# A change to a kernel

A Trainium2 kernel in raw Bass. Each change is traced through the code before it is run; then its result is given, and at the end why.

## The inputs

From the reference program:

~~~python
kernel_name = 'mk_prb_d1_jaxref_r2_cb913a'
_drawn_inputs = setup_inputs
def setup_inputs(seed: int=0):
    np.random.seed(seed)
    _w = jnp.asarray
    def _L0_attn_setup():
        import jax, jax.numpy as jnp
        import numpy as np
        D_EMB = 512
        D_ATTN = 512
        NUM_HEADS = 16
        HEAD_DIM = D_ATTN // NUM_HEADS
        SEQ = 1024
        BS = 2
        key = jax.random.key(seed)
        ks = jax.random.split(key, 6)
        s = 1.0 / np.sqrt(D_EMB)
        return {'x': jax.random.normal(ks[0], (BS, SEQ, D_EMB), dtype=jnp.float32), 'W_q': jax.random.uniform(ks[1], (D_ATTN, D_EMB), jnp.float32, -s, s), 'W_k': jax.random.uniform(ks[2], (D_ATTN, D_EMB), jnp.float32, -s, s), 'W_v': jax.random.uniform(ks[3], (D_ATTN, D_EMB), jnp.float32, -s, s), 'W_o': jax.random.uniform(ks[4], (D_ATTN, D_ATTN), jnp.float32, -s, s), 'b_o': jax.random.uniform(ks[5], (D_ATTN,), jnp.float32, -s, s)}
    _L0_attn_in = _L0_attn_setup()
    def _L0_ffn_setup():
        import jax, jax.numpy as jnp
        import numpy as np
        DIM = 512
        def _reference_tuple_inner(x, W_r, W_k, W_v, mu_r, mu_k):
            B, T, C = x.shape
            x_prev = jnp.concatenate([jnp.zeros((B, 1, C), x.dtype), x[:, :-1, :]], axis=1)
            xr = mu_r * x + (1.0 - mu_r) * x_prev
            xk = mu_k * x + (1.0 - mu_k) * x_prev
            r = jax.nn.sigmoid(jnp.einsum('btc,dc->btd', xr, W_r))
            k = jnp.einsum('btc,dc->btd', xk, W_k)
            k_act = jnp.square(jax.nn.relu(k))
            out = r * jnp.einsum('btc,dc->btd', k_act, W_v)
            new_state = x[:, -1, :]
            return (out, new_state)
        key = jax.random.key(seed)
        ks = jax.random.split(key, 6)
        B, T, C = (8, 1024, DIM)
        x = jax.random.normal(ks[0], (B, T, C), dtype=jnp.float32)
        s = 1.0 / np.sqrt(C)
        W_r = jax.random.uniform(ks[1], (C, C), jnp.float32, -s, s)
        W_k = jax.random.uniform(ks[2], (C, C), jnp.float32, -s, s)
        W_v = jax.random.uniform(ks[3], (C, C), jnp.float32, -s, s)
        mu_r = jax.random.uniform(ks[4], (C,), jnp.float32)
        mu_k = jax.random.uniform(ks[5], (C,), jnp.float32)
        return {'x': x, 'W_r': W_r, 'W_k': W_k, 'W_v': W_v, 'mu_r': mu_r, 'mu_k': mu_k}
    _L0_ffn_in = _L0_ffn_setup()
    _d = {'L0_attn_x': _L0_attn_in['x'], 'L0_attn_W_q': _L0_attn_in['W_q'], 'L0_attn_W_k': _L0_attn_in['W_k'], 'L0_attn_W_v': _L0_attn_in['W_v'], 'L0_attn_W_o': _L0_attn_in['W_o'], 'L0_attn_b_o': _L0_attn_in['b_o'], 'L0_ffn_W_r': _L0_ffn_in['W_r'], 'L0_ffn_W_k': _L0_ffn_in['W_k'], 'L0_ffn_W_v': _L0_ffn_in['W_v'], 'L0_ffn_mu_r': _L0_ffn_in['mu_r'], 'L0_ffn_mu_k': _L0_ffn_in['mu_k']}
    _x0 = _d['L0_attn_x']
    _d['L0_attn_x'] = jax.random.normal(jax.random.fold_in(jax.random.key(seed), 1), (4, 2048, 512), dtype=_x0.dtype)
    del _x0
    return _d
def setup_inputs(seed=0):
    import zlib
    import numpy as np
    out = dict(_drawn_inputs(seed))
    spreads = {}
    factors = {'L0_attn_W_q': 6.755, 'L0_attn_W_k': 6.449, 'L0_ffn_W_r': 3.158, 'L0_ffn_mu_r': 6.455}
    for name, (base, spread) in spreads.items():
        noise = np.random.default_rng([zlib.crc32(name.encode()), seed]).standard_normal(out[name].shape)
        drawn = base * np.exp(spread * noise) if base else spread * noise
        out[name] = jnp.asarray(drawn.astype(out[name].dtype))
    for name, factor in factors.items():
        out[name] = (out[name] * factor).astype(out[name].dtype)
    return out
~~~

## The kernel

This version passes the check below. Parts that the changes do not touch are left out, as marked.

~~~python
from contextlib import ExitStack
import concourse.bass as bass
from concourse import mybir
F32 = mybir.dt.float32
F32R = mybir.dt.float32r
BF16 = mybir.dt.bfloat16
ALU = mybir.AluOpType
ACT = mybir.ActivationFunctionType
AX_X = mybir.AxisListType.X
P = 128
B, T, D = 4, 2048, 512
H, HD = 16, 32
HG = P // HD
G = H // HG
BLK = 512
NB = T // BLK
ET = D // P
TT = BLK // P
QK_ROWS = 3 * HD
SCALE = float(HD) ** -0.5
EPS = 1e-5
MASKED = -1e30
FIRST = 1
DMA_FIRST = 16
def start_counters(eng, counters, dma_counters):
    for c in counters:
        eng.sem_inc(c, FIRST)
    for c in dma_counters:
        eng.sem_inc(c, DMA_FIRST)
def project_and_ffn(nc, x, w_t, b_o, mu_r, mu_k, q_hi, q_lo, k_hi, k_lo, v_all, part):
    NT = 2 * G + 4 * TT
    RING = 6
    Q0, K0, V0, R0, C0, F0 = 0, G, 2 * G, 2 * G + TT, 2 * G + 2 * TT, 2 * G + 3 * TT
    NS = 4
    with ExitStack() as ctx:
        def sb(name, shape, dt=F32):
            return ctx.enter_context(nc.sbuf_tensor(name, shape, dt))
        def sem(name):
            return ctx.enter_context(nc.semaphore(name))
# ... lines 40 to 57 left out
        ident = sb("ident", [P, P])
# ... lines 59 to 63 left out
        ring = [ctx.enter_context(nc.psum_tensor(f"ring{s}", [P, BLK], F32)) for s in range(RING)]
        tps = [ctx.enter_context(nc.psum_tensor(f"tps{s}", [P, BLK], F32)) for s in range(2)]
# ... lines 66 to 89 left out
        qk_done = sem("qk_split")
# ... lines 91 to 103 left out
        LAST_READER = [(qk_done, Q0, 2 * G), (v_done, V0, TT), (tanh_done, R0, TT), (relu_done, C0, TT),
# ... lines 105 to 416 left out
def attention(nc, q_hi, q_lo, k_hi, k_lo, v_all, ctx_t):
    NG = B * G
    KT = T // P
    STEPS = [TT * (j + 1) for j in range(NB)]
    S0 = [sum(STEPS[:j]) for j in range(NB)]
    NSTEP = sum(STEPS)
    NPAIR = NSTEP // 2
    NPR = 4
    NX = 3
    ENTRY = []
# ... lines 427 to 430 left out
    NENT = len(ENTRY)
    TAKEN = [sum(len(x) > 1 for x in ENTRY[:e + 1]) for e in range(NENT)]
    NTAKE = TAKEN[-1]
    AHEAD = 76
    ROWS_AHEAD = sum(len(x) == 1 for x in ENTRY[:AHEAD])
    def share_out():
        pieces = []
# ... lines 438 to 455 left out
    SHARE = share_out()
    NPIECE = len(SHARE) // NSTEP
    def entries_of(par, n, piece, last):
        for p in range(*SHARE[n * NPIECE + piece]):
            over, e = par + p // NENT, p % NENT
            if not (last and over == 2):
                yield over, e, par * NENT + p - AHEAD
    with ExitStack() as ctx:
        def sb(name, shape, dt=F32):
            return ctx.enter_context(nc.sbuf_tensor(name, shape, dt))
        def sem(name):
            return ctx.enter_context(nc.semaphore(name))
        qs = [sb(f"q_stack{s}", [P, HG, T], F32R) for s in range(2)]
        ks = [sb(f"k_stack{s}", [P, HG, T], F32R) for s in range(2)]
        vs = [sb(f"v_group{s}", [P, KT, P]) for s in range(2)]
        pr = [sb(f"probs{s}", [P, HG, BLK]) for s in range(NPR)]
        o_sb = [sb(f"o_sb{s}", [P, BLK]) for s in range(2)]
        s_sb = [sb(f"s_sb{s}", [P, BLK]) for s in range(2)]
        o_n = [sb(f"o_norm{s}", [P, BLK]) for s in range(2)]
        tri = sb("tri", [P, BLK])
        junk = [sb(f"junk{s}", [P, BLK]) for s in range(NX)]
        m_part = sb("m_part", [P, HG * TT, NB])
        m_neg = [sb(f"m_neg{s}", [P, HG * TT]) for s in range(2)]
        m_row = [sb(f"m_row{s}", [HG * TT, P], F32R) for s in range(2)]
        ident = sb("ident2", [P, P])
        ident_b = sb("ident_b", [P, P], BF16)
        tri_b = sb("tri_b", [P, P], BF16)
        ones = sb("ones", [P, HD])
        sT = [ctx.enter_context(nc.psum_tensor(f"scores_t{h}", [P, BLK], F32)) for h in range(NX)]
        mx = [ctx.enter_context(nc.psum_tensor(f"scores{s}", [P, BLK], F32)) for s in range(NX)]
        o_ps = ctx.enter_context(nc.psum_tensor("o_ps", [P, BLK], F32))
        s_ps = ctx.enter_context(nc.psum_tensor("s_ps", [P, BLK], F32))
        q_ld = [[sem(f"q_loaded{s}{j}") for j in range(NB)] for s in range(2)]
        kv_ld = [[sem(f"kv_loaded{s}{j}") for j in range(NB)] for s in range(2)]
        m_ld = [sem(f"m_loaded{j}") for j in range(NB)]
        o_st = [sem(f"o_stored{s}") for s in range(2)]
# ... lines 492 to 494 left out
        mm_done = sem("chunk_done")
        mx_freed = sem("chunk_taken")
        neg_done = sem("m_neg_ready")
        row_done = sem("m_row_ready")
        qk_done = sem("scores_t_done")
        ex_done = sem("probs_done")
        pv_done = sem("pv_done")
        pair_done = sem("pair_added")
        sm_done = sem("sum_done")
        o_cp = sem("o_copied")
        s_cp = sem("s_copied")
        rc_done = sem("recip_done")
        on_done = sem("o_norm_done")
        LINE = [(par, j, kt, S0[j] + kt) for par in range(2) for j in range(NB) for kt in range(STEPS[j])]
        ENDS = [x for x, (par, j, kt, n) in enumerate(LINE) if kt == STEPS[j] - 1]
        with nc.Block() as block:
            def load_q(sp, g, par, j):
                src = [a[bass.ds(g * P, P), j * BLK:(j + 1) * BLK].rearrange("(h d) t -> d h t", h=HG)
                       for a in (q_hi, q_hi, q_lo)]
                for c in range(3):
                    sp.dma_start(qs[par][c * HD:(c + 1) * HD, :, j * BLK:(j + 1) * BLK].bitcast(F32), src[c]
                                 ).then_inc(q_ld[par][j], 16)
            def load_kv(sp, g, par, j):
                src = [a[bass.ds(g * P, P), j * BLK:(j + 1) * BLK].rearrange("(h d) t -> d h t", h=HG)
                       for a in (k_hi, k_lo, k_hi)]
                for c in range(3):
                    sp.dma_start(ks[par][c * HD:(c + 1) * HD, :, j * BLK:(j + 1) * BLK].bitcast(F32), src[c]
                                 ).then_inc(kv_ld[par][j], 16)
                sp.dma_start(vs[par][:, j * TT:(j + 1) * TT, :],
                             v_all[bass.ds(g * T + j * BLK, BLK), :].rearrange("(t p) c -> p t c", p=P)
                             ).then_inc(kv_ld[par][j], 16)
            def store_m(sp, mg, par, j):
                u = j % 2
                sp.wait_ge(row_done, mg * NB + j + 1 + FIRST)
                for h in range(HG):
                    sp.dma_start(qs[par][QK_ROWS:QK_ROWS + 1, h, j * BLK:(j + 1) * BLK].bitcast(F32),
                                 m_row[u][h * TT:(h + 1) * TT, :].bitcast(F32)).then_inc(m_ld[j], 16)
            @block.sync
            def _(sp):
                start_counters(sp, [on_done, sm_done, row_done, ex_done, o_cp, s_cp], o_st)
# ... lines 535 to 540 left out
                for j in range(ROWS_AHEAD):
                    store_m(sp, 0, 0, j)
                def store_o(g0, u):
                    par, j = divmod(u, NB)
                    sp.wait_ge(on_done, g0 * NB + u + 1 + FIRST)
                    sp.dma_start(ctx_t[bass.ds((g0 + par) * P, P), j * BLK:(j + 1) * BLK], o_n[u % 2][:]
                                 ).then_inc(o_st[u % 2], 16)
                def body(g0, last):
                    for par in range(2):
                        g = g0 + par
                        for j in range(NB):
                            u = par * NB + j
                            if not last:
                                if j == NB - 1:
                                    for c in range(NB - 1):
                                        sp.wait_ge(pv_done, g * NSTEP + S0[j] + (c + 1) * TT)
                                        load_kv(sp, g + 2, par, c)
                            if u >= 1:
                                store_o(g0, u - 1)
                            if j < NB - ROWS_AHEAD:
                                store_m(sp, g, par, ROWS_AHEAD + j)
                            elif not (last and par == 1):
                                store_m(sp, g + 1, 1 - par, j - (NB - ROWS_AHEAD))
                            if not last:
                                sp.wait_ge(qk_done, g * (NSTEP * HG) + (S0[j] + STEPS[j]) * HG)
                                load_q(sp, g + 2, par, j)
                        if not last:
                            sp.wait_ge(pv_done, (g + 1) * NSTEP)
                            load_kv(sp, g + 2, par, NB - 1)
                    store_o(g0, 2 * NB - 1)
                with sp.Fori(0, NG // 2 - 1) as i:
                    body(2 * i, False)
                body(NG - 2, True)
                for s in range(2):
                    sp.wait_ge(o_st[s], NG * NB // 2 * 16 + DMA_FIRST)
            @block.gpsimd
            def _(pool):
                nc.gpsimd.memset(ones[:], 1.0).then_inc(cst, 1)
                nc.gpsimd.memset(ident[:], 1.0).then_inc(cst0, 1)
                nc.gpsimd.memset(tri[:], 0.0).then_inc(cst0, 1)
                nc.gpsimd.memset(ident_b[:], 1.0).then_inc(cst0, 1)
                nc.gpsimd.memset(tri_b[:], 0.0).then_inc(cst0, 1)
                pool.wait_ge(cst0, 4)
                nc.gpsimd.affine_select(out=ident_b[:], in_=ident_b[:], compare_op=ALU.is_equal, fill=0.0, base=0,
                                        pattern=[[-1, P]], channel_multiplier=1).then_inc(cst, 1)
# ... lines 586 to 589 left out
                nc.gpsimd.affine_select(out=tri[:, BLK - P:BLK], in_=tri[:, BLK - P:BLK], compare_op=ALU.is_ge,
                                        fill=MASKED, base=0, pattern=[[-1, P]], channel_multiplier=1).then_inc(cst, 1)
                pool.wait_ge(cst, 5)
                for s in range(2):
                    pool.wait_ge(one_rows, s)
                    nc.gpsimd.memset(ks[s][QK_ROWS:QK_ROWS + 1, :, :].bitcast(F32), 1.0).then_inc(one_rows, 1)
                pool.wait_ge(one_rows, 2)
                def body(g0):
                    def scale_o(u):
                        pool.wait_ge(rc_done, (g0 * NB + u + 1) * TT)
                        pool.wait_ge(o_st[u % 2], (g0 * NB + u - u % 2) * 8 + DMA_FIRST)
                        nc.gpsimd.tensor_tensor(o_n[u % 2][:], o_sb[u % 2][:], s_sb[u % 2][:], ALU.mult)\
                            .then_inc(on_done, 1)
                    for x, (par, j, kt, n) in enumerate(LINE):
                        g = g0 + par
                        if n % 2 == 1 and x < len(LINE) - 1:
                            col = max(kt - j * TT, 0) * P
                            pool.wait_ge(ex_done, g * (NSTEP * HG) + (n + 1) * HG + FIRST)
                            pool.wait_ge(pv_done, g * NSTEP + n)
                            even, odd = pr[(n - 1) % NPR], pr[n % NPR]
                            nc.gpsimd.tensor_tensor(even[:, :, col:], even[:, :, col:], odd[:, :, col:], ALU.add)\
                                .then_inc(pair_done, 1)
                        if x - 6 in ENDS:
                            scale_o(ENDS.index(x - 6))
                    scale_o(2 * NB - 1)
                with pool.Fori(0, NG // 2 - 1) as i:
                    body(2 * i)
                body(NG - 2)
            @block.scalar
            def _(act):
                def body(g0):
                    def copy_o(u):
                        par, j = divmod(u, NB)
                        act.wait_ge(on_done, g0 * NB + max(u - 1, 0) + FIRST)
                        act.wait_ge(pv_done, (g0 + par) * NSTEP + S0[j] + STEPS[j])
                        nc.scalar.activation(o_sb[u % 2][:], o_ps[:], ACT.Copy).then_inc(o_cp, 1)
                    def copy_s(u):
                        par, j = divmod(u, NB)
                        act.wait_ge(sm_done, (g0 + par) * NPAIR + (S0[j] + STEPS[j]) // 2 + FIRST)
                        nc.scalar.activation(s_sb[u % 2][:], s_ps[:], ACT.Copy).then_inc(s_cp, 1)
                    for x, (par, j, kt, n) in enumerate(LINE):
                        g = g0 + par
                        col = max(kt - j * TT, 0) * P
                        pairs = (n - NPR) // 2 + 1
                        act.wait_ge(sm_done, g * NPAIR + (pairs if pairs > 0 or par == 1 else 0) + FIRST)
                        for h in range(HG):
                            act.wait_ge(qk_done, g * (NSTEP * HG) + n * HG + h + 1)
                            nc.scalar.activation(pr[n % NPR][:, h, col:], sT[(x * HG + h) % NX][:, col:], ACT.Exp,
                                                 scale=SCALE).then_inc(ex_done, 1)
                        if x - 1 in ENDS:
                            copy_o(ENDS.index(x - 1))
                        if x - 2 in ENDS:
                            copy_s(ENDS.index(x - 2))
                    copy_o(2 * NB - 1)
                    copy_s(2 * NB - 1)
                with act.Fori(0, NG // 2 - 1) as i:
                    body(2 * i)
                body(NG - 2)
            @block.vector
            def _(dve):
                dve.wait_ge(cst, 5)
                def take(mg, e, bank, first=False):
                    dve.wait_ge(mm_done, mg * NENT + e + 1)
                    if len(ENTRY[e]) == 1:
                        j, = ENTRY[e]
                        if j >= 2:
                            dve.wait_ge(m_ld[j - 2], (mg + 1) * (HG * 16))
                        elif not first:
                            dve.wait_ge(m_ld[j + 2], mg * (HG * 16))
                        nc.vector.tensor_copy(m_row[j % 2][:], mx[bank][0:HG * TT, 0:P]).then_inc(row_done, 1)
                        return
                    j, h, r, c = ENTRY[e]
                    if (h, r, c) == (0, 0, 0) and not (first and j == 0):
                        dve.wait_ge(neg_done, mg * NB + j)
                    dst = m_part[:, h * TT + r, c:c + 1]
                    if c < j:
                        nc.vector.tensor_reduce(dst, mx[bank][:], AX_X, ALU.max).then_inc(mx_freed, 1)
                    else:
                        w = (r + 1) * P
                        dve.nop(nofuse=True)
                        nc.vector.tensor_tensor_reduce(
                            out=junk[bank][:, 0:w], in0=mx[bank][:, 0:w], in1=tri[:, BLK - w:BLK], scale=1.0,
                            scalar=MASKED, op0=ALU.add, op1=ALU.max, accum_out=dst).then_inc(mx_freed, 1)
                    if (h, r, c) == (HG - 1, TT - 1, j):
                        dve.wait_ge(mx_freed, mg * NTAKE + TAKEN[e])
                        nc.vector.tensor_reduce(m_neg[j % 2][:], m_part[:, :, 0:j + 1], AX_X, ALU.max,
                                                negate=True).then_inc(neg_done, 1)
                for e in range(AHEAD):
                    take(0, e, e % NX, first=True)
                def body(g0, last):
                    def invert(u, piece):
                        dve.wait_ge(s_cp, g0 * NB + u + 1 + FIRST)
                        s = s_sb[u % 2][:, piece * P:(piece + 1) * P]
                        nc.vector.reciprocal(s, s).then_inc(rc_done, 1)
                    for x, (par, j, kt, n) in enumerate(LINE):
                        for piece in range(NPIECE):
                            for over, e, place in entries_of(par, n, piece, last):
                                take(g0 + over, e, place % NX)
                        for piece in range(TT):
                            if x - 2 - piece in ENDS:
                                invert(ENDS.index(x - 2 - piece), piece)
                    for piece in range(TT):
                        invert(2 * NB - 1, piece)
                with dve.Fori(0, NG // 2 - 1) as i:
                    body(2 * i, False)
                body(NG - 2, True)
            @block.tensor
            def _(pe):
                pe.wait_ge(cst, 5)
                def entry(mg0, over, e, place, loads, mpar, first=False):
                    mg = mg0 + over
                    bank = mx[place % NX]
                    if place >= NX:
                        og, oe = divmod(over * NENT + e - NX, NENT)
                        if len(ENTRY[oe]) == 1:
                            pe.wait_ge(row_done, (mg0 + og) * NB + ENTRY[oe][0] + 1 + FIRST)
                        else:
                            pe.wait_ge(mx_freed, (mg0 + og) * NTAKE + TAKEN[oe])
                    elif not first:
                        pe.wait_ge(row_done, mg0 * NB + ROWS_AHEAD + FIRST)
                        pe.wait_ge(mx_freed, mg0 * NTAKE + TAKEN[AHEAD - 1])
                    if len(ENTRY[e]) == 1:
                        j, = ENTRY[e]
                        pe.wait_ge(neg_done, mg * NB + j + 1)
                        nc.tensor.transpose(bank[0:HG * TT, 0:P], m_neg[j % 2][:], ident[:]).then_inc(mm_done, 1)
                        return
                    j, h, r, c = ENTRY[e]
                    if (h, r, c) == (0, 0, 0):
                        pe.wait_ge(kv_ld[mpar][j], loads * 64)
                        pe.wait_ge(q_ld[mpar][j], loads * 48)
                    w = BLK if c < j else max((r + 1) * P, 2 * P)
                    q0 = j * BLK + r * P
                    nc.tensor.matmul(bank[:, 0:w], qs[mpar][0:QK_ROWS, h, q0:q0 + P],
                                     ks[mpar][0:QK_ROWS, h, c * BLK:c * BLK + w], start=True, stop=True)\
                        .then_inc(mm_done, 1)
                for e in range(AHEAD):
                    entry(0, 0, e, e, 1, 0, first=True)
                pe.wait_ge(one_rows, 2)
                def body(i, g0, last):
                    def scores(x, h):
                        par, j, kt, n = LINE[x]
                        q = x * HG + h
                        bank = sT[q % NX]
                        if kt == 0 and h == 0:
                            pe.wait_ge(m_ld[j], (g0 + par + 1) * (HG * 16))
                        pe.wait_ge(ex_done, g0 * (NSTEP * HG) + max(q + 1 - NX, 0) + FIRST)
                        col = min(max(kt - j * TT, 0) * P, BLK - 2 * P)
                        last = nc.tensor.matmul(bank[:, col:], ks[par][0:QK_ROWS + 1, h, kt * P:(kt + 1) * P],
                                                qs[par][0:QK_ROWS + 1, h, j * BLK + col:(j + 1) * BLK],
                                                start=True, stop=True)
                        if kt >= j * TT:
                            d = (kt - j * TT) * P
                            last = nc.tensor.matmul(bank[:, d:d + P], ident_b[:], tri_b[:], start=False, stop=True,
                                                    skip_group_check=True)
                        last.then_inc(qk_done, 1)
                    def side_by_side(dst, par, j, kt, lhs, stop):
                        col = max(kt - j * TT, 0) * P
                        for h in range(HG):
                            last = nc.tensor.matmul(dst[h * HD:(h + 1) * HD, col:], lhs[h],
                                                    pr[(S0[j] + kt) % NPR][:, h, col:], start=(kt == 0), stop=stop)
                        return last
                    def weigh(par, j, kt, n):
                        g = g0 + par
                        pe.wait_ge(ex_done, g * (NSTEP * HG) + (n + 1) * HG + FIRST)
                        if kt == 0:
                            pe.wait_ge(o_cp, g * NB + j + FIRST)
                        side_by_side(o_ps, par, j, kt, [vs[par][:, kt, h * HD:(h + 1) * HD] for h in range(HG)],
                                     kt == STEPS[j] - 1).then_inc(pv_done, 1)
                    def total(par, j, kt, n, alone=False):
                        g = g0 + par
                        if kt == 0:
                            pe.wait_ge(s_cp, g * NB + j + FIRST)
                        if not alone:
                            pe.wait_ge(pair_done, i * (2 * NPAIR - 1) + par * NPAIR + n // 2 + 1)
                        last = side_by_side(s_ps, par, j, kt, [ones[:]] * HG, kt == STEPS[j] - 2 and not alone)
                        if alone:
                            last = side_by_side(s_ps, par, j, kt + 1, [ones[:]] * HG, True)
                        last.then_inc(sm_done, 1)
                    for x, (par, j, kt, n) in enumerate(LINE):
                        def entries(piece):
                            for over, e, place in entries_of(par, n, piece, last):
                                entry(g0, over, e, place, i + 1 + over // 2, over % 2)
                        scores(x, 0)
                        entries(0)
                        scores(x, 1)
                        entries(1)
                        if x >= 1:
                            weigh(*LINE[x - 1])
                        entries(2)
                        scores(x, 2)
                        entries(3)
                        scores(x, 3)
                        entries(4)
                        if x >= 3 and x % 2 == 1:
                            total(*LINE[x - 3])
                        entries(5)
                    weigh(*LINE[-1])
                    total(*LINE[-2], alone=True)
                with pe.Fori(0, NG // 2 - 1) as i:
                    body(i, 2 * i, False)
                body(NG // 2 - 1, NG - 2, True)
def project_out(nc, ctx_t, w_o, part, out):
    NBLK = B * NB
    with ExitStack() as ctx:
        def sb(name, shape, dt=F32):
            return ctx.enter_context(nc.sbuf_tensor(name, shape, dt))
        def sem(name):
            return ctx.enter_context(nc.semaphore(name))
# ... lines 798 to 804 left out
        ps = [ctx.enter_context(nc.psum_tensor(f"out_ps{s}", [P, D], F32)) for s in range(2 * TT)]
# ... lines 806 to 815 left out
        with nc.Block() as block:
# ... lines 817 to 837 left out
            def _(act):
                act.wait_ge(w_ld, 16)
                nc.scalar.activation(w_hi[:], w_raw[:], ACT.Copy).then_inc(whi, 1)
                with act.Fori(0, B) as i:
                    for j in range(NB):
                        s = j % 2
                        n = i * NB + j
                        half = i * (NB // 2) + j // 2
                        act.wait_ge(c_ld[s], half * 16 + 16)
                        act.wait_ge(done, (i * NB + max(j - 1, 0)) * TT + FIRST)
                        nc.scalar.activation(c_hi[s][:], c_raw[s][:], ACT.Copy).then_inc(chi, 1)
                        if j >= 1:
                            act.wait_ge(added, n * TT + FIRST)
                            act.dma_start(out[bass.ds(i * T + (j - 1) * BLK, BLK), :]
                                          .rearrange("(t p) d -> p t d", p=P), res[1 - s][:]).then_inc(stored[1 - s], 16)
                    act.wait_ge(added, (i + 1) * (NB * TT) + FIRST)
                    act.dma_start(out[bass.ds(i * T + (NB - 1) * BLK, BLK), :]
                                  .rearrange("(t p) d -> p t d", p=P), res[1][:]).then_inc(stored[1], 16)
            @block.gpsimd
            def _(pool):
                with pool.Fori(0, B) as i:
                    for j in range(NB):
                        s = j % 2
                        pool.wait_ge(chi, i * NB + j + 1)
                        nc.gpsimd.tensor_tensor(c_lo[s][:], c_raw[s][:], c_hi[s][:].bitcast(F32), ALU.subtract)\
                            .then_inc(clo, 1)
            @block.vector
            def _(dve):
                dve.wait_ge(whi, 1)
                nc.vector.tensor_tensor(w_lo[:], w_raw[:], w_hi[:].bitcast(F32), ALU.subtract).then_inc(wlo, 1)
                with dve.Fori(0, B) as i:
                    for j in range(NB):
                        s = j % 2
                        n = i * NB + j
                        half = i * (NB // 2) + j // 2
                        dve.wait_ge(r_ld[s], half * 16 + 16)
                        for t in range(TT):
                            dve.wait_ge(done, n * TT + t + 1 + FIRST)
                            nc.vector.tensor_tensor(res[s][:, t, :], ps[s * TT + t][:], res[s][:, t, :], ALU.add)\
                                .then_inc(added, 1)
            @block.tensor
            def _(pe):
                pe.wait_ge(wlo, 1)
                with pe.Fori(0, B) as i:
                    for j in range(NB):
                        s = j % 2
                        n = i * NB + j
                        pe.wait_ge(clo, n + 1 + FIRST)
                        pe.wait_ge(added, (i * NB + max(j - 1, 0)) * TT + FIRST)
                        for t in range(TT):
                            pairs = [(ax[:, e, t * P:(t + 1) * P], wx[:, e, :]) for e in range(ET)
                                     for ax, wx in ((c_hi[s], w_hi), (c_hi[s], w_lo), (c_lo[s], w_hi))]
                            for k, (lhs, rhs) in enumerate(pairs):
                                last = nc.tensor.matmul(ps[s * TT + t][:], lhs, rhs, start=(k == 0),
                                                        stop=(k == len(pairs) - 1))
                            last.then_inc(done, 1)
def build_program(nc, x, w_t, w_o, b_o, mu_r, mu_k, out):
    def scratch(name, shape, dt=F32):
        return nc.dram_tensor(name, shape, dt, kind="Internal").ap()
# ... lines 897 to 903 left out
def kernel(**inputs):
# ... lines 905 to 921 left out
    h = {k: nc.dram_tensor(f"in_{k}", v.shape, _mybir.dt.from_np(v.dtype), kind="ExternalInput").ap()
         for k, v in laid.items()}
    out = nc.dram_tensor("out_0", (B * T, D), _mybir.dt.float32, kind="ExternalOutput").ap()
# ... lines 925 to 928 left out
~~~

## The check

Each version is built for the chip and then run in the instruction-level simulator with its race detector on. The run must end, and the outputs must be finite and agree with the reference within bounds. A version can fail by a data race, a semaphore race, a deadlock, NaN or inf, wrong values, a read of memory that it has not written, or a refusal by the build. The simulator fills memory that was never written with NaN and refuses most reads of bytes that still belong to an earlier tile.

## Change 1, to the kernel above

~~~diff
--- before.py
+++ after.py
@@ -455,11 +455,25 @@
         return out
     SHARE = share_out()
     NPIECE = len(SHARE) // NSTEP
-    def entries_of(par, n, piece, last):
-        for p in range(*SHARE[n * NPIECE + piece]):
-            over, e = par + p // NENT, p % NENT
-            if not (last and over == 2):
-                yield over, e, par * NENT + p - AHEAD
+    def step(x):
+        over, n = divmod(x, NSTEP)
+        j = max(j for j in range(NB) if S0[j] <= n)
+        return over, j, n - S0[j], n
+    def unit_ended(x, last):
+        over, j, kt, n = step(x)
+        return over * NB + j if x >= 0 and kt == STEPS[j] - 1 and not (last and over == 2) else None
+    PEEL = 6
+    NPAIRS = NG // 2
+    PAIR = 2 * NSTEP
+    def entries_of(x, last):
+        over, j, kt, n = step(x)
+        pieces = [[(over + p // NENT, p % NENT) for p in range(*SHARE[n * NPIECE + k])] for k in range(NPIECE)]
+        return [[x for x in piece if not (last and x[0] >= 2)] for piece in pieces]
+    def bank(place, period):
+        return place % period % NX
+    def bank_before(place, period):
+        at = place % period
+        return place - NX if at >= NX else place - at - 1 - (period - 1 - at) % NX
     with ExitStack() as ctx:
         def sb(name, shape, dt=F32):
             return ctx.enter_context(nc.sbuf_tensor(name, shape, dt))
@@ -505,8 +519,6 @@
         s_cp = sem("s_copied")
         rc_done = sem("recip_done")
         on_done = sem("o_norm_done")
-        LINE = [(par, j, kt, S0[j] + kt) for par in range(2) for j in range(NB) for kt in range(STEPS[j])]
-        ENDS = [x for x, (par, j, kt, n) in enumerate(LINE) if kt == STEPS[j] - 1]
         with nc.Block() as block:
             def load_q(sp, g, par, j):
                 src = [a[bass.ds(g * P, P), j * BLK:(j + 1) * BLK].rearrange("(h d) t -> d h t", h=HG)
@@ -525,13 +537,13 @@
                              ).then_inc(kv_ld[par][j], 16)
             def store_m(sp, mg, par, j):
                 u = j % 2
-                sp.wait_ge(row_done, mg * NB + j + 1 + FIRST)
+                sp.wait_ge(row_done, mg * NB + j + 1)
                 for h in range(HG):
                     sp.dma_start(qs[par][QK_ROWS:QK_ROWS + 1, h, j * BLK:(j + 1) * BLK].bitcast(F32),
                                  m_row[u][h * TT:(h + 1) * TT, :].bitcast(F32)).then_inc(m_ld[j], 16)
             @block.sync
             def _(sp):
-                start_counters(sp, [on_done, sm_done, row_done, ex_done, o_cp, s_cp], o_st)
+                start_counters(sp, [on_done], o_st)
                 for j in range(NB):
                     load_kv(sp, 0, 0, j)
                     load_q(sp, 0, 0, j)
@@ -568,7 +580,7 @@
                             sp.wait_ge(pv_done, (g + 1) * NSTEP)
                             load_kv(sp, g + 2, par, NB - 1)
                     store_o(g0, 2 * NB - 1)
-                with sp.Fori(0, NG // 2 - 1) as i:
+                with sp.Fori(0, NPAIRS - 1) as i:
                     body(2 * i, False)
                 body(NG - 2, True)
                 for s in range(2):
@@ -594,61 +606,64 @@
                     pool.wait_ge(one_rows, s)
                     nc.gpsimd.memset(ks[s][QK_ROWS:QK_ROWS + 1, :, :].bitcast(F32), 1.0).then_inc(one_rows, 1)
                 pool.wait_ge(one_rows, 2)
-                def body(g0):
-                    def scale_o(u):
+                def at(g0, x, last):
+                    over, j, kt, n = step(x)
+                    g = g0 + over
+                    if n % 2 == 1 and not (last and over == 2):
+                        col = max(kt - j * TT, 0) * P
+                        pool.wait_ge(ex_done, (g * NSTEP + n + 1) * HG)
+                        pool.wait_ge(pv_done, g * NSTEP + n)
+                        even, odd = pr[(x - 1) % NPR], pr[x % NPR]
+                        nc.gpsimd.tensor_tensor(even[:, :, col:], even[:, :, col:], odd[:, :, col:], ALU.add)\
+                            .then_inc(pair_done, 1)
+                    u = unit_ended(x - 6, last)
+                    if u is not None:
                         pool.wait_ge(rc_done, (g0 * NB + u + 1) * TT)
                         pool.wait_ge(o_st[u % 2], (g0 * NB + u - u % 2) * 8 + DMA_FIRST)
                         nc.gpsimd.tensor_tensor(o_n[u % 2][:], o_sb[u % 2][:], s_sb[u % 2][:], ALU.mult)\
                             .then_inc(on_done, 1)
-                    for x, (par, j, kt, n) in enumerate(LINE):
-                        g = g0 + par
-                        if n % 2 == 1 and x < len(LINE) - 1:
-                            col = max(kt - j * TT, 0) * P
-                            pool.wait_ge(ex_done, g * (NSTEP * HG) + (n + 1) * HG + FIRST)
-                            pool.wait_ge(pv_done, g * NSTEP + n)
-                            even, odd = pr[(n - 1) % NPR], pr[n % NPR]
-                            nc.gpsimd.tensor_tensor(even[:, :, col:], even[:, :, col:], odd[:, :, col:], ALU.add)\
-                                .then_inc(pair_done, 1)
-                        if x - 6 in ENDS:
-                            scale_o(ENDS.index(x - 6))
-                    scale_o(2 * NB - 1)
-                with pool.Fori(0, NG // 2 - 1) as i:
-                    body(2 * i)
-                body(NG - 2)
+                for x in range(PEEL):
+                    at(0, x, False)
+                with pool.Fori(0, NPAIRS - 1) as i:
+                    for x in range(PEEL, PAIR + PEEL):
+                        at(2 * i, x, False)
+                for x in range(PEEL, PAIR + PEEL):
+                    at(NG - 2, x, True)
             @block.scalar
             def _(act):
-                def body(g0):
-                    def copy_o(u):
-                        par, j = divmod(u, NB)
+                def at(g0, x, last):
+                    over, j, kt, n = step(x)
+                    g = g0 + over
+                    if not (last and over == 2):
+                        col = max(kt - j * TT, 0) * P
+                        if x >= NPR:
+                            act.wait_ge(sm_done, g0 * NPAIR + (x - NPR) // 2 + 1)
+                        for h in range(HG):
+                            act.wait_ge(qk_done, (g * NSTEP + n) * HG + h + 1)
+                            nc.scalar.activation(pr[x % NPR][:, h, col:], sT[bank(x * HG + h, PAIR * HG)][:, col:],
+                                                 ACT.Exp, scale=SCALE).then_inc(ex_done, 1)
+                    u = unit_ended(x - 1, last)
+                    if u is not None:
                         act.wait_ge(on_done, g0 * NB + max(u - 1, 0) + FIRST)
-                        act.wait_ge(pv_done, (g0 + par) * NSTEP + S0[j] + STEPS[j])
+                        act.wait_ge(pv_done, g0 * NSTEP + x)
                         nc.scalar.activation(o_sb[u % 2][:], o_ps[:], ACT.Copy).then_inc(o_cp, 1)
-                    def copy_s(u):
-                        par, j = divmod(u, NB)
-                        act.wait_ge(sm_done, (g0 + par) * NPAIR + (S0[j] + STEPS[j]) // 2 + FIRST)
+                    u = unit_ended(x - 2, last)
+                    if u is not None:
+                        act.wait_ge(sm_done, g0 * NPAIR + (x - 1) // 2)
                         nc.scalar.activation(s_sb[u % 2][:], s_ps[:], ACT.Copy).then_inc(s_cp, 1)
-                    for x, (par, j, kt, n) in enumerate(LINE):
-                        g = g0 + par
-                        col = max(kt - j * TT, 0) * P
-                        pairs = (n - NPR) // 2 + 1
-                        act.wait_ge(sm_done, g * NPAIR + (pairs if pairs > 0 or par == 1 else 0) + FIRST)
-                        for h in range(HG):
-                            act.wait_ge(qk_done, g * (NSTEP * HG) + n * HG + h + 1)
-                            nc.scalar.activation(pr[n % NPR][:, h, col:], sT[(x * HG + h) % NX][:, col:], ACT.Exp,
-                                                 scale=SCALE).then_inc(ex_done, 1)
-                        if x - 1 in ENDS:
-                            copy_o(ENDS.index(x - 1))
-                        if x - 2 in ENDS:
-                            copy_s(ENDS.index(x - 2))
-                    copy_o(2 * NB - 1)
-                    copy_s(2 * NB - 1)
-                with act.Fori(0, NG // 2 - 1) as i:
-                    body(2 * i)
-                body(NG - 2)
+                for x in range(PEEL):
+                    at(0, x, False)
+                with act.Fori(0, NPAIRS - 1) as i:
+                    for x in range(PEEL, PAIR + PEEL):
+                        at(2 * i, x, False)
+                for x in range(PEEL, PAIR + PEEL):
+                    at(NG - 2, x, True)
             @block.vector
             def _(dve):
                 dve.wait_ge(cst, 5)
-                def take(mg, e, bank, first=False):
+                def take(mg0, over, e, first=False):
+                    mg = mg0 + over
+                    s = bank(over * NENT + e - AHEAD, 2 * NENT)
                     dve.wait_ge(mm_done, mg * NENT + e + 1)
                     if len(ENTRY[e]) == 1:
                         j, = ENTRY[e]
@@ -656,138 +671,141 @@
                             dve.wait_ge(m_ld[j - 2], (mg + 1) * (HG * 16))
                         elif not first:
                             dve.wait_ge(m_ld[j + 2], mg * (HG * 16))
-                        nc.vector.tensor_copy(m_row[j % 2][:], mx[bank][0:HG * TT, 0:P]).then_inc(row_done, 1)
+                        nc.vector.tensor_copy(m_row[j % 2][:], mx[s][0:HG * TT, 0:P]).then_inc(row_done, 1)
                         return
                     j, h, r, c = ENTRY[e]
                     if (h, r, c) == (0, 0, 0) and not (first and j == 0):
                         dve.wait_ge(neg_done, mg * NB + j)
                     dst = m_part[:, h * TT + r, c:c + 1]
                     if c < j:
-                        nc.vector.tensor_reduce(dst, mx[bank][:], AX_X, ALU.max).then_inc(mx_freed, 1)
+                        nc.vector.tensor_reduce(dst, mx[s][:], AX_X, ALU.max).then_inc(mx_freed, 1)
                     else:
                         w = (r + 1) * P
                         dve.nop(nofuse=True)
                         nc.vector.tensor_tensor_reduce(
-                            out=junk[bank][:, 0:w], in0=mx[bank][:, 0:w], in1=tri[:, BLK - w:BLK], scale=1.0,
+                            out=junk[s][:, 0:w], in0=mx[s][:, 0:w], in1=tri[:, BLK - w:BLK], scale=1.0,
                             scalar=MASKED, op0=ALU.add, op1=ALU.max, accum_out=dst).then_inc(mx_freed, 1)
                     if (h, r, c) == (HG - 1, TT - 1, j):
                         dve.wait_ge(mx_freed, mg * NTAKE + TAKEN[e])
                         nc.vector.tensor_reduce(m_neg[j % 2][:], m_part[:, :, 0:j + 1], AX_X, ALU.max,
                                                 negate=True).then_inc(neg_done, 1)
                 for e in range(AHEAD):
-                    take(0, e, e % NX, first=True)
-                def body(g0, last):
-                    def invert(u, piece):
-                        dve.wait_ge(s_cp, g0 * NB + u + 1 + FIRST)
-                        s = s_sb[u % 2][:, piece * P:(piece + 1) * P]
-                        nc.vector.reciprocal(s, s).then_inc(rc_done, 1)
-                    for x, (par, j, kt, n) in enumerate(LINE):
-                        for piece in range(NPIECE):
-                            for over, e, place in entries_of(par, n, piece, last):
-                                take(g0 + over, e, place % NX)
-                        for piece in range(TT):
-                            if x - 2 - piece in ENDS:
-                                invert(ENDS.index(x - 2 - piece), piece)
+                    take(0, 0, e, first=True)
+                def at(g0, x, last):
+                    for piece in entries_of(x, last):
+                        for over, e in piece:
+                            take(g0, over, e)
                     for piece in range(TT):
-                        invert(2 * NB - 1, piece)
-                with dve.Fori(0, NG // 2 - 1) as i:
-                    body(2 * i, False)
-                body(NG - 2, True)
+                        u = unit_ended(x - 2 - piece, last)
+                        if u is not None:
+                            dve.wait_ge(s_cp, g0 * NB + u + 1)
+                            sums = s_sb[u % 2][:, piece * P:(piece + 1) * P]
+                            nc.vector.reciprocal(sums, sums).then_inc(rc_done, 1)
+                for x in range(PEEL):
+                    at(0, x, False)
+                with dve.Fori(0, NPAIRS - 1) as i:
+                    for x in range(PEEL, PAIR + PEEL):
+                        at(2 * i, x, False)
+                for x in range(PEEL, PAIR + PEEL):
+                    at(NG - 2, x, True)
             @block.tensor
             def _(pe):
                 pe.wait_ge(cst, 5)
-                def entry(mg0, over, e, place, loads, mpar, first=False):
-                    mg = mg0 + over
-                    bank = mx[place % NX]
-                    if place >= NX:
-                        og, oe = divmod(over * NENT + e - NX, NENT)
+                def entry(i, over, e, first=False):
+                    mpar, mg = over % 2, 2 * i + over
+                    place = over * NENT + e - AHEAD
+                    dst = mx[bank(place, 2 * NENT)]
+                    if not (first and e < NX):
+                        og, oe = divmod(bank_before(place, 2 * NENT) + AHEAD, NENT)
                         if len(ENTRY[oe]) == 1:
-                            pe.wait_ge(row_done, (mg0 + og) * NB + ENTRY[oe][0] + 1 + FIRST)
+                            pe.wait_ge(row_done, (2 * i + og) * NB + ENTRY[oe][0] + 1)
                         else:
-                            pe.wait_ge(mx_freed, (mg0 + og) * NTAKE + TAKEN[oe])
-                    elif not first:
-                        pe.wait_ge(row_done, mg0 * NB + ROWS_AHEAD + FIRST)
-                        pe.wait_ge(mx_freed, mg0 * NTAKE + TAKEN[AHEAD - 1])
+                            pe.wait_ge(mx_freed, (2 * i + og) * NTAKE + TAKEN[oe])
                     if len(ENTRY[e]) == 1:
                         j, = ENTRY[e]
                         pe.wait_ge(neg_done, mg * NB + j + 1)
-                        nc.tensor.transpose(bank[0:HG * TT, 0:P], m_neg[j % 2][:], ident[:]).then_inc(mm_done, 1)
+                        nc.tensor.transpose(dst[0:HG * TT, 0:P], m_neg[j % 2][:], ident[:]).then_inc(mm_done, 1)
                         return
                     j, h, r, c = ENTRY[e]
                     if (h, r, c) == (0, 0, 0):
-                        pe.wait_ge(kv_ld[mpar][j], loads * 64)
-                        pe.wait_ge(q_ld[mpar][j], loads * 48)
+                        pe.wait_ge(kv_ld[mpar][j], (i + over // 2 + 1) * 64)
+                        pe.wait_ge(q_ld[mpar][j], (i + over // 2 + 1) * 48)
                     w = BLK if c < j else max((r + 1) * P, 2 * P)
                     q0 = j * BLK + r * P
-                    nc.tensor.matmul(bank[:, 0:w], qs[mpar][0:QK_ROWS, h, q0:q0 + P],
+                    nc.tensor.matmul(dst[:, 0:w], qs[mpar][0:QK_ROWS, h, q0:q0 + P],
                                      ks[mpar][0:QK_ROWS, h, c * BLK:c * BLK + w], start=True, stop=True)\
                         .then_inc(mm_done, 1)
+                def scores(g0, x, h):
+                    over, j, kt, n = step(x)
+                    par = over % 2
+                    q = x * HG + h
+                    dst = sT[bank(q, PAIR * HG)]
+                    if kt == 0 and h == 0:
+                        pe.wait_ge(m_ld[j], (g0 + over + 1) * (HG * 16))
+                    if q >= NX:
+                        pe.wait_ge(ex_done, g0 * (NSTEP * HG) + bank_before(q, PAIR * HG) + 1)
+                    col = min(max(kt - j * TT, 0) * P, BLK - 2 * P)
+                    last = nc.tensor.matmul(dst[:, col:], ks[par][0:QK_ROWS + 1, h, kt * P:(kt + 1) * P],
+                                            qs[par][0:QK_ROWS + 1, h, j * BLK + col:(j + 1) * BLK],
+                                            start=True, stop=True)
+                    if kt >= j * TT:
+                        d = (kt - j * TT) * P
+                        last = nc.tensor.matmul(dst[:, d:d + P], ident_b[:], tri_b[:], start=False, stop=True,
+                                                skip_group_check=True)
+                    last.then_inc(qk_done, 1)
+                def side_by_side(dst, x, lhs):
+                    over, j, kt, n = step(x)
+                    col = max(kt - j * TT, 0) * P
+                    for h in range(HG):
+                        last = nc.tensor.matmul(dst[h * HD:(h + 1) * HD, col:], lhs[h], pr[x % NPR][:, h, col:],
+                                                start=(kt == 0), stop=(kt >= STEPS[j] - (1 if dst is o_ps else 2)))
+                    return last
+                def weigh(g0, x):
+                    over, j, kt, n = step(x)
+                    pe.wait_ge(ex_done, (g0 * NSTEP + x + 1) * HG)
+                    if kt == 0 and x > 0:
+                        pe.wait_ge(o_cp, (g0 + over) * NB + j)
+                    side_by_side(o_ps, x, [vs[over % 2][:, kt, h * HD:(h + 1) * HD] for h in range(HG)])\
+                        .then_inc(pv_done, 1)
+                def total(g0, x):
+                    over, j, kt, n = step(x)
+                    if kt == 0 and x > 0:
+                        pe.wait_ge(s_cp, (g0 + over) * NB + j)
+                    pe.wait_ge(pair_done, g0 * NPAIR + x // 2 + 1)
+                    side_by_side(s_ps, x, [ones[:]] * HG).then_inc(sm_done, 1)
+                def at(i, g0, x, last):
+                    entries = entries_of(x, last)
+                    def begin(piece):
+                        for over, e in entries[piece]:
+                            entry(i, over, e)
+                    live = not (last and x >= PAIR)
+                    if live:
+                        scores(g0, x, 0)
+                        begin(0)
+                        scores(g0, x, 1)
+                        begin(1)
+                    if x >= 1 and not (last and x > PAIR):
+                        weigh(g0, x - 1)
+                    if live:
+                        begin(2)
+                        scores(g0, x, 2)
+                        begin(3)
+                        scores(g0, x, 3)
+                        begin(4)
+                    if x >= 3 and x % 2 == 1 and not (last and x - 3 >= PAIR):
+                        total(g0, x - 3)
+                    if live:
+                        begin(5)
                 for e in range(AHEAD):
-                    entry(0, 0, e, e, 1, 0, first=True)
+                    entry(0, 0, e, first=True)
                 pe.wait_ge(one_rows, 2)
-                def body(i, g0, last):
-                    def scores(x, h):
-                        par, j, kt, n = LINE[x]
-                        q = x * HG + h
-                        bank = sT[q % NX]
-                        if kt == 0 and h == 0:
-                            pe.wait_ge(m_ld[j], (g0 + par + 1) * (HG * 16))
-                        pe.wait_ge(ex_done, g0 * (NSTEP * HG) + max(q + 1 - NX, 0) + FIRST)
-                        col = min(max(kt - j * TT, 0) * P, BLK - 2 * P)
-                        last = nc.tensor.matmul(bank[:, col:], ks[par][0:QK_ROWS + 1, h, kt * P:(kt + 1) * P],
-                                                qs[par][0:QK_ROWS + 1, h, j * BLK + col:(j + 1) * BLK],
-                                                start=True, stop=True)
-                        if kt >= j * TT:
-                            d = (kt - j * TT) * P
-                            last = nc.tensor.matmul(bank[:, d:d + P], ident_b[:], tri_b[:], start=False, stop=True,
-                                                    skip_group_check=True)
-                        last.then_inc(qk_done, 1)
-                    def side_by_side(dst, par, j, kt, lhs, stop):
-                        col = max(kt - j * TT, 0) * P
-                        for h in range(HG):
-                            last = nc.tensor.matmul(dst[h * HD:(h + 1) * HD, col:], lhs[h],
-                                                    pr[(S0[j] + kt) % NPR][:, h, col:], start=(kt == 0), stop=stop)
-                        return last
-                    def weigh(par, j, kt, n):
-                        g = g0 + par
-                        pe.wait_ge(ex_done, g * (NSTEP * HG) + (n + 1) * HG + FIRST)
-                        if kt == 0:
-                            pe.wait_ge(o_cp, g * NB + j + FIRST)
-                        side_by_side(o_ps, par, j, kt, [vs[par][:, kt, h * HD:(h + 1) * HD] for h in range(HG)],
-                                     kt == STEPS[j] - 1).then_inc(pv_done, 1)
-                    def total(par, j, kt, n, alone=False):
-                        g = g0 + par
-                        if kt == 0:
-                            pe.wait_ge(s_cp, g * NB + j + FIRST)
-                        if not alone:
-                            pe.wait_ge(pair_done, i * (2 * NPAIR - 1) + par * NPAIR + n // 2 + 1)
-                        last = side_by_side(s_ps, par, j, kt, [ones[:]] * HG, kt == STEPS[j] - 2 and not alone)
-                        if alone:
-                            last = side_by_side(s_ps, par, j, kt + 1, [ones[:]] * HG, True)
-                        last.then_inc(sm_done, 1)
-                    for x, (par, j, kt, n) in enumerate(LINE):
-                        def entries(piece):
-                            for over, e, place in entries_of(par, n, piece, last):
-                                entry(g0, over, e, place, i + 1 + over // 2, over % 2)
-                        scores(x, 0)
-                        entries(0)
-                        scores(x, 1)
-                        entries(1)
-                        if x >= 1:
-                            weigh(*LINE[x - 1])
-                        entries(2)
-                        scores(x, 2)
-                        entries(3)
-                        scores(x, 3)
-                        entries(4)
-                        if x >= 3 and x % 2 == 1:
-                            total(*LINE[x - 3])
-                        entries(5)
-                    weigh(*LINE[-1])
-                    total(*LINE[-2], alone=True)
-                with pe.Fori(0, NG // 2 - 1) as i:
-                    body(i, 2 * i, False)
-                body(NG // 2 - 1, NG - 2, True)
+                for x in range(PEEL):
+                    at(0, 0, x, False)
+                with pe.Fori(0, NPAIRS - 1) as i:
+                    for x in range(PEEL, PAIR + PEEL):
+                        at(i, 2 * i, x, False)
+                for x in range(PEEL, PAIR + PEEL):
+                    at(NPAIRS - 1, NG - 2, x, True)
 def project_out(nc, ctx_t, w_o, part, out):
     NBLK = B * NB
     with ExitStack() as ctx:
~~~

### Trace

**1. The hunks, in order.**
- Helpers: `LINE`, `ENDS` and the old `entries_of` go. `step`, `unit_ended`, `PEEL = 6`, `PAIR`, `bank` and `bank_before` come in.
- Sync: `start_counters` keeps only `on_done` and `o_st`; `row_done` waits lose `FIRST`.
- Pool, Scalar, Vector and Tensor: each `body` becomes `at(..., x, ...)`. It runs for x = 0..5 once, x = 6..85 in seven trips, and x = 6..85 with `last`.
- Touched state: banks `mx`, `sT`, `o_ps`, `s_ps`; slots `pr`, `o_sb`, `s_sb`; counters `ex_done`, `sm_done`, `row_done`, `o_cp`, `s_cp`, `pair_done`. Shapes are unchanged and there are no new buffers.

**2. Constants.** STEPS = 4, 8, 12, 16; S0 = 0, 4, 12, 24; NSTEP = 40, PAIR = 80, NPAIR = 20, NG = 16, NPAIRS = 8. With tuple entries (h, r, c<=j) and four single ones, NENT = 164 and NTAKE = 160. The list's construction is left out; the period 2*NENT = 328 rests on that count. `NPIECE` is 6 by its use, `entries(0)` to `entries(5)`.

**3. Do the removed starting values leave a wait short or zero?** Every increment of `ex_done`, `sm_done`, `row_done`, `o_cp` and `s_cp` now comes from the producer alone. Exp of head q waits for nothing from x < 4 and otherwise for `(x - NPR) // 2 + 1`, at least 1. `scores` waits only if `q >= NX`, `weigh` and `total` at kt = 0 only if x > 0. Each reader's `+ FIRST` on those five is gone. `on_done` keeps both the increment and `FIRST` in `store_o` and the Scalar copy. Pool's first increment of it still follows `o_st >= 16`, which sync raises after `on_done`. The counts agree.

**4. Do the score banks line up across a trip edge?** The period is 320, and 320 % 3 = 2.
- q = 320: bank 0, `bank_before` = 320-0-1-(319%3=1) = 318, bank 0.
- q = 321: 321-1-1-(318%3=0) = 319, bank 1.
- q = 322: 322-2-1-(317%3=2) = 317, bank 2.

The wait is `g0*160 + before + 1`, exactly that exp. Scalar reads `bank(x * HG + h, PAIR * HG)`, the same formula. At x = 6, q = 24 waits for 21, which the previous trip's x = 85 supplied as q = 341. All three waits at x = 80 need exps of step 79, whose scores the PE issued earlier, so no cycle arises.

**5. The `mx` banks.** In the opening, e = 0 has place -76, 252 in the period, bank 0; e follows as e % 3. For e = 3 the predecessor is e = 0. Places 0, 1, 2 find predecessors -1, -4+1 = -3 and -2, entries 75, 73, 74 with banks 0, 1, 2. Place 328 finds 327, og = 2, oe = 75. `take` computes the same bank. Entries whose predecessor is a row wait on `row_done`, others on `mx_freed` at `TAKEN[oe]`, both raised by in-order Vector work. This closes for any NENT, since `bank_before` handles the remainder.

**6. Is each step run once?** Trip i ends at x = 85 (group g0+2, n = 5); trip i+1 starts at 6. PE: `weigh(84)` is at 85, then `weigh(5)` at 6. `total(82)` is at 85, then `total(4)` at 7. Vector: unit 8 piece 0 falls at x = 85, pieces 1..3 at the next x = 6, 7, 8 as unit 0, the same `s_sb[0]`. Pool: `unit_ended(x - 6)` sees 0..79, units 0..7. In the last pass `weigh(79)` is at 80, `total(78)` at 81, copies at 80 and 81, reciprocals at 81..84 and the scaling at 85. Negative x gives None through `x >= 0`. Nothing is skipped or doubled.

**7. Reuse of `pr`.** 80 % 4 = 0, so slots carry over. For x = 80, `sm_done >= g0*20 + 39` means `total(76)` is complete, the reader of slot 0. For x = 81 the count is again 39. Slot 1 was read by Pool's add for 76/77, which precedes `total(76)`, and by `weigh(77)` at PE step 78, before `total(76)` at step 79. The Trainium skill's TensorE page says matmuls start and complete in program order, which closes the weigh reader.

**8. The pair at the end of a group pair.** Formerly step 79 was totalled alone; now Pool adds it at x = 79 after `pv_done >= 79`, so `weigh(78)` has read the even tile. `total(78)` waits `pair_done >= g0*20 + 40`, and Pool has made 40. `stop` comes at kt = 14 of 16. The old correction `2 * NPAIR - 1` is gone with the lone case. Columns are those of every other diagonal pair.

**9. `o_ps`, `s_ps` and the copies.** Unit 7: Scalar at x = 80 waits `pv_done >= g0*40+80`; `weigh(80)` at PE step 81 waits `o_cp >= (g0+2)*4`. Its `s_ps` copy waits `sm_done >= g0*20+40`; `total(80)` at step 83 waits `s_cp >= (g0+2)*4`. Unit 8 at x = 84 waits `on_done >= g0*4+8`, unit 6 scaled, the last reader of `o_sb[0]` and `s_sb[0]`. In the next trip unit 1 at x = 12 waits for old unit 7. Each reader is covered.

**10. Does the sync queue deadlock against the overlap?** `store_o(g0, 7)` needs Pool at x = 85, where the pair add first waits for exp of step 85. So nothing sync issues after that store may be needed by scores up to 85. Those need `m_ld[0]` at x = 80 and `m_ld[1]` at x = 84 for group g0+2. The margin depends on `ROWS_AHEAD`. Blocks 0 and 1 have 48 chunks and two rows, 50 entries, so with rows within 26 entries of their block, AHEAD = 76 gives 2. The placing lines are left out. With 2, sync stores row 0 at par = 1, j = 2 and row 1 at j = 3, both ahead of the blocked store. Row 2 is first read at x = 92.

**11. Other loads in that window.** Steps 80..85 fetch entries p from 76, about four a step, hence group g0+2 only. Their `q_ld[0]` and `kv_ld[0]` loads were issued during par = 0 and waits use `i + 2`. Vector row copies for j >= 2 need `m_ld[0]` or `m_ld[1]`, already stored. Sync's `pv_done >= (g0+2)*40` is met by `weigh(79)` at step 80, which needs none of sync's later work. No cycle shows.

**12. Overwrites by loads.** `load_q` still follows the block's last `qk_done`; the last `load_kv` follows all 40 weighings. The next increments of `m_ld[0]` wait for scores of the next group's block 1, after PE and Vector have passed their waits. No wait can be met by foreign increments.

**13. Build matters.** Nested names (`x` in the comprehension, `bank` as a function, `dst is o_ps`) resolve properly. Operands and engines are as before; Pool's add stays in SBUF.

**14. Forecast.** No fault was found. The riskiest new access is the score row read at x = 84 before sync's blocked store of unit 7; `store_m(sp, g + 1, 1 - par, ...)` placed earlier closes it. The residual doubt is the unprinted entry order. A pass is expected.

Verdict before the run: it passes the check (chance of passing: 87 in 100).

### Result

The version passed the check.

## Why change 1 passed

A near version deadlocked:

~~~text
DeadlockException: Deadlock detected!
simulate(): machine quiescent with 8 timeline(s) still parked — deadlock:
  The program has branches, so an instruction said to be still to come may never run.
  Core 0: ACT is stuck at I-15279 (Activation, kernel.py:649): pv_done (Sem176) is 640 and must be >= 644. Everything found on this core that adds to it has run; PE I-29606 (Matmult, kernel.py:760) is the last in program order.
  Core 0: SP is stuck at I-29624 (EventSemaphore): barrier_Pool_Activation_PE_DVE_SP_release (Sem97) is 0 and must be >= 1. PL I-29627 (EventSemaphore) would add 4, but comes 1 instruction after I-29626, where PL is stuck; 1 more instruction would add to it.
[cut]
~~~

From that version to this one:

~~~diff
--- before.py
+++ after.py
@@ -460,7 +460,7 @@
         j = max(j for j in range(NB) if S0[j] <= n)
         return over, j, n - S0[j], n
-    def unit_ended(x):
+    def unit_ended(x, last):
         over, j, kt, n = step(x)
-        return over * NB + j if x >= 0 and kt == STEPS[j] - 1 else None
+        return over * NB + j if x >= 0 and kt == STEPS[j] - 1 and not (last and over == 2) else None
     PEEL = 6
     NPAIRS = NG // 2
@@ -617,5 +617,5 @@
                         nc.gpsimd.tensor_tensor(even[:, :, col:], even[:, :, col:], odd[:, :, col:], ALU.add)\
                             .then_inc(pair_done, 1)
-                    u = unit_ended(x - 6)
+                    u = unit_ended(x - 6, last)
                     if u is not None:
                         pool.wait_ge(rc_done, (g0 * NB + u + 1) * TT)
@@ -643,10 +643,10 @@
                             nc.scalar.activation(pr[x % NPR][:, h, col:], sT[bank(x * HG + h, PAIR * HG)][:, col:],
                                                  ACT.Exp, scale=SCALE).then_inc(ex_done, 1)
-                    u = unit_ended(x - 1)
+                    u = unit_ended(x - 1, last)
                     if u is not None:
                         act.wait_ge(on_done, g0 * NB + max(u - 1, 0) + FIRST)
                         act.wait_ge(pv_done, g0 * NSTEP + x)
                         nc.scalar.activation(o_sb[u % 2][:], o_ps[:], ACT.Copy).then_inc(o_cp, 1)
-                    u = unit_ended(x - 2)
+                    u = unit_ended(x - 2, last)
                     if u is not None:
                         act.wait_ge(sm_done, g0 * NPAIR + (x - 1) // 2)
@@ -697,5 +697,5 @@
                             take(g0, over, e)
                     for piece in range(TT):
-                        u = unit_ended(x - 2 - piece)
+                        u = unit_ended(x - 2 - piece, last)
                         if u is not None:
                             dve.wait_ge(s_cp, g0 * NB + u + 1)
~~~

The riskiest place is the last pass. It runs x = 6..85 like the loop trips, but with g0 = 14 there is no group 16, and steps 80 to 85 exist only to drain the tail. PE stops there: `if x >= 1 and not (last and x > PAIR)` makes `weigh(79)` the last, so `pv_done` ends at 16 × 40 = 640.

Scalar at x = 84 asks about step 83, which is over = 2, kt = 3, the end of a four-step block. In the near version `unit_ended(x - 1)` returns 8 there. The `on_done` wait needs 64, which units up to 6 supply, and then `act.wait_ge(pv_done, g0 * NSTEP + x)` asks for 560 + 84 = 644. The message reports exactly this: 640, must be >= 644, with everything that adds to it already run.

The added `not (last and over == 2)`, with `last` passed in, gives None instead. It also drops the sum copy at x = 85 and Vector's wait there for `s_cp` 65, when only 64 copies would have been made (not run as a separate stall). Pool only looks back to step 79, so its call was harmless. The rule, from code and message: a wait may not ask for more increments than the program makes.

On a chip. No chip run of this version is shown, and a pass in the simulator leaves that open.

The trace in hindsight. The forecast was right. Step 6 decided it, by listing the last pass up to the scaling at x = 85. It never asked why no unit 8 is copied at x = 84 there, nor quoted `not (last and over == 2)`; step 9 takes unit 8 only inside the loop. Steps 4, 5, 7, 8 and 9 recount correctly.

Step 3: "waits for nothing from x < 4" is false as worded. Those exps skip `sm_done` but wait on `qk_done`, from 1 upward. Its next sentence is also too wide: at x = 0 `scores` still waits on `m_ld[0]`, `weigh` on `ex_done` and `total` on `pair_done`; only the copy waits and, for q below `NX`, the bank waits are skipped.

Steps 2, 10 and 11 rest on left-out lines: the building of `ENTRY`, hence 164 and `ROWS_AHEAD` = 2, and `SHARE`. The pass settles in the simulator that the sync order does not deadlock; it does not print those counts.

To carry over. When a loop body is shifted so that one trip does the head of the next, evaluate every engine's delayed tail work at the last pass's extra steps, and compare each wait target with the total its producer reaches there.
